# A change to a kernel

A Trainium2 kernel in raw Bass. Each change is traced through the code before it is run; then its result is given, and at the end why.

## The inputs

From the reference program:

~~~python
kernel_name = 'mk_xattn_seq_d4_seqx_r4_45b73f'
~~~

The reference program's inputs, by name, type and shape:

~~~text
x: float32 [8, 512, 256]
ctx_1024: float32 [8, 512, 256]
mask_BxSxS2_bk0: bool [8, 512, 512]
mask_SxS_bk1: bool [512, 512]
L0_xattn_qn_w: float32 [256]
L0_xattn_qn_b: float32 [256]
L0_xattn_cn_w: float32 [256]
L0_xattn_cn_b: float32 [256]
L0_xattn_n2_w: float32 [256]
L0_xattn_n2_b: float32 [256]
L0_xattn_q_w: float32 [256, 256]
L0_xattn_kv_w: float32 [256, 512]
L0_xattn_proj_w: float32 [256, 256]
L0_xattn_proj_b: float32 [256]
L0_xattn_fc1_w: float32 [256, 1024]
L0_xattn_fc1_b: float32 [1024]
L0_xattn_fc2_w: float32 [1024, 256]
L0_xattn_fc2_b: float32 [256]
L1_xattn_ca_qw: float32 [256, 256]
L1_xattn_ca_qb: float32 [256]
L1_xattn_ca_kw: float32 [256, 256]
L1_xattn_ca_kb: float32 [256]
L1_xattn_ca_vw: float32 [256, 256]
L1_xattn_ca_vb: float32 [256]
L1_xattn_ca_ow: float32 [256, 256]
L1_xattn_ca_ob: float32 [256]
L1_xattn_sa_qw: float32 [256, 256]
L1_xattn_sa_qb: float32 [256]
L1_xattn_sa_kw: float32 [256, 256]
L1_xattn_sa_kb: float32 [256]
L1_xattn_sa_vw: float32 [256, 256]
L1_xattn_sa_vb: float32 [256]
L1_xattn_sa_ow: float32 [256, 256]
L1_xattn_sa_ob: float32 [256]
L1_xattn_w1: float32 [256, 1024]
L1_xattn_b1: float32 [1024]
L1_xattn_w2: float32 [1024, 256]
L1_xattn_b2: float32 [256]
L1_xattn_ln1_g: float32 [256]
L1_xattn_ln1_b: float32 [256]
L1_xattn_ln2_g: float32 [256]
L1_xattn_ln2_b: float32 [256]
L1_xattn_ln3_g: float32 [256]
L1_xattn_ln3_b: float32 [256]
L2_xattn_ln1_g: float32 [256]
L2_xattn_ln1_b: float32 [256]
L2_xattn_w_qkv: float32 [768, 256]
L2_xattn_w_prj1: float32 [256, 256]
L2_xattn_b_prj1: float32 [256]
L2_xattn_ln2_g: float32 [256]
L2_xattn_ln2_b: float32 [256]
L2_xattn_w_q: float32 [256, 256]
L2_xattn_w_kv: float32 [512, 256]
L2_xattn_w_prj2: float32 [256, 256]
L2_xattn_b_prj2: float32 [256]
L2_xattn_ln3_g: float32 [256]
L2_xattn_ln3_b: float32 [256]
L2_xattn_w_fc1: float32 [1024, 256]
L2_xattn_b_fc1: float32 [1024]
L2_xattn_w_fc2: float32 [256, 1024]
L2_xattn_b_fc2: float32 [256]
L3_xattn_wq: float32 [256, 1024]
L3_xattn_wk: float32 [256, 1024]
L3_xattn_wv: float32 [256, 1024]
L3_xattn_wo: float32 [1024, 256]
L3_xattn_norm_w: float32 [256]
~~~

## The kernel

This version passes the check below. Parts that the changes do not touch are left out, as marked.

~~~python
from contextlib import ExitStack
import numpy as np
import concourse.bass as bass
from concourse import mybir
P = 128
B = 8
S = 512
D = 256
C = D // P
T = S // P
H = 16
DH = D // H
DL = 64
# ... lines 14 to 16 left out
G = H // 4
STEPS = G * T
SLOTS = 2 * STEPS
NP = H // 2
# ... lines 21 to 29 left out
AX = mybir.AxisListType.X
STAGES = range(5)
OWN_KEYS = (2, 3)
MASKED = (0, 2)
CAUSAL = 3
BIASED = (1, 2)
MLP = (0, 2, 4)
def head(g, j):
# ... lines 38 to 62 stand in the diff
    def __init__(self, s, b, parity):
        self.s, self.b, self.parity = s, b, parity
class Body:
    def __init__(self, prev, cur, nxt, count_masks=False):
        self.prev, self.cur, self.nxt = prev, cur, nxt
# ... lines 68 to 84 stand in the diff
    def maxima(self):
        n, steps = LEADS[self.mlp] if self.cur is not None else 2 * STEPS, []
        for i, counts in enumerate(maxima_plan(self.mlp, self.out)):
            if self.cur is None and i < STEPS // 2:
# ... lines 89 to 91 left out
            for k in counts:
                pairs = range(n, n + k)
                n += k
                step.append([divmod(at, 2 * STEPS) for at in pairs if at < 2 * STEPS or self.nxt is not None])
            steps.append(tuple(step))
            if self.mlp and i == MLP_AFTER:
                n += IN_BLOCK
        return steps
    def at(self, slot):
        return [(who, u) for k, who, u in self.uses if k == slot]
def tail_extras(n, kt):
# ... lines 103 to 108 left out
    if kt == 1 and m == 5 and b + 1 < B:
        names += [f"x{b + 1}_{c}" for c in range(C)]
# ... lines 111 to 114 left out
    if kt >= 2 and m in (1, 2) and b:
        names.append(f"y{b - 1}_{2 * m + kt - 4}")
    if kt >= 2 and 3 <= m < 7 and b + 1 < B:
        names.append(f"v{b + 1}_{2 * m + kt - 8}")
    return names
TAIL_FIRST = [f"x0_{c}" for c in range(C)] + ["q0", "k0", "q1", "k1"] + [f"v0_{i}" for i in range(2 * T)] + ["m0"]
TAIL_END = [f"s{PAIRS - 1}"] + [f"y{B - 1}_{t}" for t in range(T)]
TAIL = TAIL_FIRST + [name for at in range(PAIRS * T) for name in tail_extras(*divmod(at, T))] + TAIL_END
TAIL_AT = {name: i for i, name in enumerate(TAIL)}
assert len(TAIL_AT) == len(TAIL)
class Place:
    def __init__(self, body, before, step=0, i=0):
        self.body, self.before, self.step, self.i = body, before, step, i
    def fills(self, who, use):
# ... lines 129 to 134 stand in the diff
        out.append((0, [(Body(s - 1 if s else None, s, s), B - 1, 0, 1)]))
        out.append((B // 2 - 1, [(Body(s, s, s), o - 1, o, o + 1) for o in (1, 2)]))
        out.append((0, [(Body(s, s, s + 1 if s < 4 else None, count_masks=s == 1), B - 2, B - 1, 0)]))
    out.append((0, [(Body(4, None, None), B - 1, None, None)]))
    return out
def with_leads(parts):
    bodies = [body for _, part in parts for body, *_ in part]
    for body, after in zip(bodies, bodies[1:]):
        body.out = LEADS[after.mlp]
    return parts
SCHEDULE = with_leads(schedule())
FILLS = sum(len(body.uses) * max(turns, 1) for turns, bodies in SCHEDULE for body, *_ in bodies)
# ... lines 147 to 149 left out
for _n in ("gc", "bc"):
    VECS[_n] = C
for _s in BIASED:
# ... lines 153 to 164 left out
N_QKV = 3 * C * D + D
N_WO = C * D + 2 * D
def reads(s):
    return 2 if s in (*MASKED, CAUSAL) else 1
def per_unit(s):
    mlp = 1 if s in MLP else 0
# ... lines 171 to 187 left out
def build(nc, x, ctx, ctxT, maskB, maskBT, maskS, maskST, vecs, wa, wm1, wm2, w5, eye, tri, triT, out):
    with ExitStack() as stack:
        def sb(name, shape, dt=F32):
            return stack.enter_context(nc.sbuf_tensor(name, shape, dt))
        def ps(name, shape):
            return stack.enter_context(nc.psum_tensor(name, shape, F32))
        def semaphore(name):
            return stack.enter_context(nc.semaphore(name))
        sem = {n: semaphore(n) for n in PER[0]}
        small_full = semaphore("small_full")
        small_read = semaphore("small_read")
# ... lines 199 to 202 left out
        qkv_in = semaphore("qkv_in")
# ... lines 204 to 222 left out
        tail_exp_done = semaphore("tail_exp_done")
        tail_pv_done = semaphore("tail_pv_done")
        tail_summed = semaphore("tail_summed")
        tail_o_scaled = semaphore("tail_o_scaled")
# ... lines 227 to 232 stand in the diff
                step = sum(len(body.uses) for body, *_ in bodies)
                def one_turn(i, before):
                    for body, *bs in bodies:
                        units = [None if st is None else Unit(st, 2 * i + o if turns else o, o % 2)
                                 for st, o in zip((body.prev, body.cur, body.nxt), bs)]
                        run(Place(body, before, step if turns else 0, i), *units)
                        before += len(body.uses)
                if turns:
                    with eng.Fori(0, turns) as i:
                        one_turn(i, before)
                else:
                    one_turn(0, before)
                before += step * max(turns, 1)
                yield before
            assert before == FILLS
# ... lines 248 to 255 left out
        xw = sb("xw", [P, T, D])
        xe = sb("xe", [P, T, D])
        xn = sb("xn", [P, T, D])
        hT = sb("hT", [P, C, S])
        cT = sb("cT", [P, C, S])
        gel = sb("gel", [P, FC, S])
        gel_flat = gel[:].rearrange("p m n -> p (m n)")
        stats = sb("stats", [P, 2, T, 6])
        mom = sb("mom", [P, 2, T, 2])
        var = sb("var", [P, 4, T])
        rstd = sb("rstd", [P, 2, T])
        eps = sb("eps", [P, 2, T])
        mhalf = sb("mhalf", [P, T])
        scratch = sb("scratch", [P, 16])
        parts = sb("parts", [P, 8 * S + P], BF16)
        low5 = sb("low5", [P, 2, 8 * S])
        out5 = sb("out5", [P, 2, 8 * S])
        V = sb("V", [P, 2, T, H, 32])
        probs = sb("probs", [P, 2, 4, S])
# ... lines 275 to 281 stand in the diff
        vtmp = sb("vtmp", [P, S])
        Wqkv = sb("Wqkv", [P, N_QKV])
        Wo = sb("Wo", [P, N_WO])
        W1 = sb("W1", [P, C, FF])
        W2 = sb("W2", [P, FC, D])
        vec = sb("vec", [P, NVEC])
        v_row = Wqkv[:, 3 * C * D:]
        o_row, z_row = Wo[:, C * D:(C + 1) * D], Wo[:, (C + 1) * D:]
        ident = sb("ident", [P, P])
        identb = sb("identb", [P, P], BF16)
        onesb = sb("onesb", [P, P], BF16)
        onesf = sb("onesf", [P, DL])
        trib = sb("trib", [P, 2, P], BF16)
        tri_row = sb("tri_row", [P, S], BF16)
        trif = probs[:, 0, 0, 0:2 * P].rearrange("p (a n) -> p a n", a=2)
        Qf = low5[:, 0].rearrange("p (u a c n) -> p u a c n", u=2, a=2, c=C)
        Kf = low5[:, 1].rearrange("p (u a c n) -> p u a c n", u=2, a=2, c=C)
        Qb = out5[:, 0, 0:4 * S].bitcast(BF16).rearrange("p (u a c n) -> p u a c n", u=2, a=2, c=C)
        Kb = out5[:, 0, 4 * S:6 * S].bitcast(BF16).rearrange("p (u c n) -> p u c n", u=2, c=C)
# ... lines 301 to 304 left out
        cn = gel_flat[:, T * D:2 * T * D].rearrange("p (t d) -> p t d", t=T)
        hM = out5[:, 1, 4 * S:6 * S].rearrange("p (c n) -> p c n", c=C)
        oC, rB = oN[:, 0:C, :], oN[:, C:2 * C, :]
# ... lines 308 to 325 left out
        wq, wk, wv = (Wqkv[:, i * C * D:(i + 1) * C * D].rearrange("p (c n) -> p c n", c=C) for i in range(3))
        wo = Wo[:, 0:C * D].rearrange("p (c n) -> p c n", c=C)
        def v_(name, i=0):
            return vec[:, VCOL[name] + i:VCOL[name] + i + 1]
        def rows_of(j):
            return slice(32 * j, 32 * (j + 1))
        psS_both = ps("psS", [P, 2, S])
# ... lines 333 to 341 left out
        def _(sp):
            def tokens(a):
                return a.rearrange("(t p) d -> p t d", p=P)
            def at_row(a, u):
                a = a[u.b]
                return a if isinstance(u.b, int) else bass.AP(tensor=a.tensor, offset=sp.snap(a.offset), ap=a.ap)
            def store_outputs(u, g):
                sp.wait_ge(sem["o_out"], count("o_out", u, g + 1))
                sp.dma_start(o_mid[u.parity, g], oT[:, g % 2, :]).then_inc(sem[f"o_stored{g % 2}"], 16)
            def gather_outputs(u):
                for k in range(2):
                    sp.wait_ge(sem[f"o_stored{k}"], count(f"o_stored{k}", u, 32))
                strips = o_mid[u.parity].rearrange("g (j r) n -> g j r n", j=4)
                sp.dma_start(sums[:], strips[:, :, DH, :].rearrange("g j (q n) -> g j q n", n=DL)).then_inc(sem["sums_in"], 16)
                for c in range(C):
                    for a in range(2):
                        g = 2 * c + a
                        sp.dma_start(oC[DL * a:DL * (a + 1), c, :], strips[g, :, 0:DH, :]).then_inc(sem["o_in"], 16)
            def spread_recips(u):
                sp.wait_ge(sem["recip"], count("recip", u, PER[u.s]["recip"]))
                sp.dma_start(r_mid[u.parity].rearrange("g j (q n) -> (g j q) n", n=DL), rsum[:, 0, :]).then_inc(sem["recip_out"], 16)
                sp.wait_ge(sem["recip_out"], count("recip_out", u, 16))
                for c in range(C):
                    rows = r_mid[u.parity, 2 * c:2 * c + 2].rearrange("a j n -> (a j) n")
                    rows = bass.AP(tensor=rows.tensor, offset=rows.offset, ap=[list(rows.ap[0]), [0, DH], list(rows.ap[1])])
# ... lines 367 to 373 stand in the diff
                    src = tokens(at_row(x if nxt.s == 0 else x_mid, nxt))
                    if positive(n := count("normed", nxt, 0)):
                        sp.wait_ge(sem["normed"], n)
                    sp.dma_start(xw[:], src).then_inc(sem["x_in"], 16)
                if prev is not None:
                    src = tokens(at_row(x if prev.s == 0 else x_mid, prev))
                    if positive(n := count("x_out", prev, 0)):
                        sp.wait_ge(sem["x_out"], n)
                    sp.dma_start(xe[:], src).then_inc(sem["xe_in"], 16)
                if nxt is not None:
                    if nxt.s == 0:
                        src = tokens(at_row(ctx, nxt))
                        if positive(n := count("pens", nxt, 0)):
                            sp.wait_ge(sem["pens"], n)
                        sp.dma_start(cw, src).then_inc(sem["ctx_in"], 16)
# ... lines 389 to 400 stand in the diff
                    store_outputs(cur, 1)
                if prev is not None:
                    store(place, prev)
                if cur is not None:
                    store_outputs(cur, 2)
            for dst, src in ((vec[:], vecs), (ident[:], eye), (trif[:, 0], tri), (trif[:, 1], triT)):
                sp.dma_start(dst, src).then_inc(consts_in, 16)
            sp.dma_start(Wqkv[:], wa[0, :, 0:N_QKV]).then_inc(qkv_in, 16)
# ... lines 409 to 419 stand in the diff
                        sp.dma_start(Wo[:], wa[s, :, N_QKV:]).then_inc(wo_in, 16)
                    if s in (1, 3):
                        sp.dma_start(W1[:], wm1[(s + 1) // 2]).then_inc(wm_in, 16)
                        sp.dma_start(W2[:], wm2[(s + 1) // 2]).then_inc(wm_in, 16)
                    if s == 1:
                        for i, m in enumerate((maskS, maskST)):
                            sp.dma_start(masks[:, i, :].rearrange("p (t n) -> p t n", t=T),
                                         m.rearrange("(t p) n -> p t n", p=P)).then_inc(maskS_in, 16)
                if n == 6:
# ... lines 429 to 431 left out
                    copies = bass.AP(tensor=valid_mid.tensor, offset=valid_mid.offset, ap=[[0, H], [1, S]])
                    sp.dma_start(valid64[:], copies.rearrange("h (q n) -> h q n", n=DL)).then_inc(valid_in, 16)
            sp.wait_ge(sem["x_out"], AHEAD["x_out"] + 16 * B * 5)
            for b in range(B):
                if b >= 2:
                    sp.wait_ge(out_stored, 16 * (b - 1))
                sp.dma_start(x5[b % 2][:], tokens(x_mid[b])).then_inc(tail_x_in[b % 2], 16)
# ... lines 439 to 441 left out
                sp.dma_start(c5[b % 2], ctxT[b].rearrange("(c p) n -> p c n", p=P)).then_inc(tail_c_in[b % 2], 16)
                if b == 0:
                    for i, dst in enumerate((Wq5[:], Wk5, Wv5, Wo5)):
                        sp.dma_start(dst, w5[i].rearrange("p (c n) -> p c n", c=NP if i == 3 else C)).then_inc(w5_in, 16)
                if b >= 1:
                    name = f"y{b - 1}_{T - 1}"
                    sp.wait_ge(tail_small_read[tail_bank(name)], tail_fills(name) + 2)
                    sp.dma_start(tokens(out[b - 1]), x5[(b - 1) % 2][:]).then_inc(out_stored, 16)
            name = f"y{B - 1}_{T - 1}"
            sp.wait_ge(tail_small_read[tail_bank(name)], tail_fills(name) + 2)
            sp.dma_start(tokens(out[B - 1]), x5[(B - 1) % 2][:]).then_inc(out_stored, 16)
            sp.wait_ge(out_stored, 16 * B)
        @block.tensor
        def _(pe):
            def transposes(dst, c, src):
# ... lines 457 to 465 stand in the diff
                    for c in range(n):
                        last = nc.tensor.matmul(dst[:, i * D:(i + 1) * D], src[:, c, t * P:(t + 1) * P], w[:, c, :],
                                                start=c == 0, stop=c == n - 1)
                return last
            def max_scores(place, u, i, k, ahead):
                g, qt = divmod(i, T)
                c, a, q = g // 2, g % 2, u.parity
# ... lines 473 to 479 stand in the diff
                if positive(r := count("s_read", u, (2 * i + k) * reads(u.s))):
                    pe.wait_ge(sem["s_read"], r)
                for e in range(2):
                    j = 2 * (1 - k) + e
                    last = nc.tensor.matmul(psS[e][:, 0:n], Qb[rows_of(j), q, a, c, qt * P:(qt + 1) * P], Kb[rows_of(j), q, c, 0:n],
                                            start=True, stop=True)
                last.then_inc(sem["s_full"], 1)
            def exp_scores(place, u, i):
                g, kt = divmod(i, T)
                c, a, q = g // 2, g % 2, u.parity
                q0 = kt * P if u.s == CAUSAL else 0
                if kt == 0:
                    pe.wait_ge(small_read, place.fills("cur", f"m{g}") + 2 if g else place.start() + 1)
# ... lines 493 to 497 left out
                for j in range(4):
                    last = nc.tensor.matmul(psT[j][:, q0:S], Kf[rows_of(j), q, a, c, kt * P:(kt + 1) * P], Qf[rows_of(j), q, a, c, q0:S],
# ... lines 500 to 502 left out
                for j in range(4):
                    if u.s in MASKED:
                        last = nc.tensor.matmul(psT[j], identb[:], pens[:, 1, kt * S:(kt + 1) * S], start=False, stop=True)
                    if u.s == CAUSAL:
# ... lines 507 to 515 stand in the diff
                for j in range(4):
                    last = nc.tensor.matmul(psO[32 * j:32 * j + 32, q0:S], V[:, u.parity, kt, head(g, j), :],
                                            probs[:, i % 2, j, q0:S], start=kt == 0, stop=kt == T - 1)
                last.then_inc(sem["pv_done"], 1)
# ... lines 520 to 558 stand in the diff
                last.then_inc(small_full, 1)
            def hidden(place, u, m):
                if m >= 2:
                    pe.wait_ge(sem["f_read"], count("f_read", u, m - 1))
                for c in range(C):
                    if m == 0:
                        pe.wait_ge(small_read, place.fills("prev", f"h{c}") + 2)
                    last = nc.tensor.matmul(psT[m % 2], W1[:, c, m * P:(m + 1) * P], hM[:, c, :], start=c == 0, stop=c == C - 1)
                last.then_inc(sem["f_full"], 1)
            def from_hidden(place, u, t, part):
                if t == 0 and part == 0:
                    pe.wait_ge(sem["f_read"], count("f_read", u, FC))
                dst = psT[2] if t < 2 else small[:]
                for m in range(FC // 2 * part, FC // 2 * (part + 1)):
                    last = nc.tensor.matmul(dst[:, (t % 2) * D:(t % 2 + 1) * D], gel[:, m, t * P:(t + 1) * P], W2[:, m, :],
                                            start=m == 0, stop=m == FC - 1)
                if t == 1 and part:
                    last.then_inc(sem["z_full"], 1)
                if t == 3 and part:
                    last.then_inc(small_full, 1)
            def mlp(place, u, cur, nxt):
                def maximum_next(n):
                    if nxt is not None:
                        max_scores(place, nxt, n // 2, n % 2, True)
                if cur is not None:
                    pe.wait_ge(sem["exp_done"], count("exp_done", cur, 2 * (MLP_AFTER + 1)))
                for m in range(FC):
# ... lines 586 to 592 stand in the diff
                        maximum_next(FC + 2 * t + part)
            def body(place, prev, cur, nxt):
                units = (cur, nxt)
                def maxima(pairs):
                    for ahead, n in pairs:
# ... lines 598 to 604 stand in the diff
                        if after_mlp:
                            pe.wait_ge(sem["z_read"], count("z_read", prev, 1))
                        exp_scores(place, cur, i)
                    for owner, use in place.body.at(2 * i):
                        fill(place, owner, use, prev, cur, nxt)
# ... lines 610 to 618 stand in the diff
                        fill(place, owner, use, prev, cur, nxt)
                    maxima(after)
                    if place.body.mlp and i == MLP_AFTER:
                        mlp(place, prev, cur, nxt)
# ... lines 623 to 625 left out
            for n, _ in enumerate(walk(pe, body)):
# ... lines 627 to 631 left out
            def tail_fill(name):
                bank = tail_bank(name)
                dst = tail_small[bank]
                kind = name[0]
                i, part = (int(k) for k in (name[1:] + "_0").split("_")[:2])
# ... lines 637 to 670 left out
            def tail_max_scores(at):
                n, qt = divmod(at, T)
# ... lines 673 to 707 left out
            pe.wait_ge(small_read, FILLS + 1)
# ... lines 709 to 734 left out
        def _(act):
            def exponentials(u, i, pair):
                q0 = (i % T) * P if u.s == CAUSAL else 0
# ... lines 738 to 740 left out
                two = slice(2 * pair, 2 * pair + 2)
                nc.scalar.activation(probs[:, i % 2, two, q0:S], psT_all[:, two, q0:S], ACT.Exp, scale=float(DH) ** -0.5)\
                    .then_inc(sem["exp_done"], 1)
            def take_outputs(u, g):
                act.wait_ge(sem["pv_done"], count("pv_done", u, T * (g + 1)))
                if positive(k := count(f"o_stored{g % 2}", u, 16 * (g // 2))):
                    act.wait_ge(sem[f"o_stored{g % 2}"], k)
# ... lines 748 to 775 stand in the diff
            def gelus(u):
                for m in range(FC):
                    act.wait_ge(sem["f_full"], count("f_full", u, m + 1))
                    nc.scalar.activation(gel[:, m, :], psT[m % 2], ACT.Gelu, bias=v_(f"f{u.s}", m)).then_inc(sem["f_read"], 1)
            def body(place, prev, cur, nxt):
                for slot in range(SLOTS):
                    i, half = divmod(slot, 2)
                    if half == 0 and cur is not None:
                        exponentials(cur, i, 0)
                        exponentials(cur, i, 1)
                    for who, use in place.body.at(slot):
                        take(place, who, use, prev, cur, nxt)
                    if slot == 0 and prev is not None:
                        take_outputs(prev, G - 1)
                    if half == 0 and i % T == 0 and i and cur is not None:
                        take_outputs(cur, i // T - 1)
                    if nxt is not None and nxt.s == 0 and slot == MASKS_AT[place.body.mlp]:
                        act.wait_ge(sem["mask_in"], count("mask_in", nxt, 32))
                        if cur is not None:
                            act.wait_ge(sem["s_read"], count("s_read", cur, 2 * STEPS * reads(cur.s)))
# ... lines 796 to 809 left out
            def tail_take(name):
                kind = name[0]
                i, part = (int(k) for k in (name[1:] + "_0").split("_")[:2])
# ... lines 813 to 844 left out
        def _(dve):
# ... lines 846 to 863 left out
            def normalise(k, src, dst, tiles=range(T), centre=True):
                for t in tiles:
                    r = rstd[:, k, t:t + 1]
                    if centre:
                        last = nc.vector.tensor_scalar(dst[:, t, :], src[:, t, :], mom[:, k, t, 0:1], r, ALU.subtract, ALU.mult)
                    else:
                        last = nc.vector.tensor_scalar(dst[:, t, :], src[:, t, :], r, None, ALU.mult)
                return last
            def maximum(u, i, k):
                g, qt = divmod(i, T)
                n = (qt + 1) * P if u.s == CAUSAL else S
                row = MAX_ROW[g % 2] + DL * (1 - k)
                dve.wait_ge(sem["s_full"], count("s_full", u, 2 * i + k + 1))
                if reads(u.s) == 2:
                    penalty = tri_row[:, S - n:S] if u.s == CAUSAL else pens[:, 0, qt * S:(qt + 1) * S]
                    if u.s == 0 and i == 0 and k == 0:
                        dve.wait_ge(sem["pens"], count("pens", u, 1))
                    if positive(r := count("s_read", u, 2 * (2 * i + k))):
                        dve.wait_ge(sem["s_read"], r)
                    nc.vector.memset(scratch[:, 6:7], 0.0)
# ... lines 884 to 920 stand in the diff
                if kind == "w":
                    dve.wait_ge(small_read, place.fills(who, use) + 2)
                    nc.vector.tensor_scalar(vtmp[:], valid[:], 1.0, None, ALU.min).then_inc(valid_set, 1)
# ... lines 924 to 926 left out
                    nc.vector.tensor_tensor(valid[:], valid[:], vtmp[:], ALU.mult).then_inc(valid_set, 1)
            def reciprocals(u):
# ... lines 929 to 934 left out
                nc.vector.tensor_tensor(rsum[:, 0, :], rsum[:, 1, :], valid64[:], ALU.mult).then_inc(sem["recip"], 1)
            def take_hidden(place, u, k):
# ... lines 937 to 940 left out
                else:
                    dve.wait_ge(small_full, place.fills("prev", "z") + 1)
                xs = xe[:, 2 * k:2 * k + 2, :]
                nc.vector.tensor_tensor(xs, xs, src.rearrange("p (t n) -> p t n", t=2), ALU.add)\
                    .then_inc(small_read if k else sem["z_read"], 1)
            def between(place, slot, prev, nxt):
                mlp = place.body.mlp
                if nxt is not None:
                    if slot in X_STATS:
                        if slot == X_STATS[0]:
                            dve.wait_ge(sem["x_in"], count("x_in", nxt, 16))
                        before_attention(nxt, xw, 1, X_STATS.index(slot))
                    if slot == X_NORMALISE[0]:
                        dve.wait_ge(sem["rstd"], count("rstd", nxt, 1))
                        normalise(0, xw, xn, halves(0))
                    if slot == X_NORMALISE[1]:
                        normalise(0, xw, xn, halves(1)).then_inc(sem["normed"], 1)
                if nxt is not None and nxt.s == 0:
                    if slot in C_STATS[mlp]:
                        if slot == C_STATS[mlp][0]:
                            dve.wait_ge(sem["ctx_in"], count("ctx_in", nxt, 16))
                        before_attention(nxt, cw, 2, C_STATS[mlp].index(slot))
                    if slot == C_NORMALISE[mlp][0]:
                        dve.wait_ge(sem["rstd"], count("rstd", nxt, 2))
                        normalise(0, cw, cn, halves(0))
                    if slot == C_NORMALISE[mlp][1]:
                        normalise(0, cw, cn, halves(1)).then_inc(sem["normed"], 1)
                if prev is not None and slot == RECIP_AT:
# ... lines 969 to 975 stand in the diff
                        dve.wait_ge(sem["stats_m"], count("stats_m", prev, 1))
                        nc.vector.memset(scratch[:, 3:4], 0.0)
                        aggregate(1).then_inc(sem["moments_m"], 1)
                    if slot == MLP_NORMALISE[0]:
                        dve.wait_ge(sem["rstd_m"], count("rstd_m", prev, 1))
                        normalise(1, xe, xn, halves(0))
                    if slot == MLP_NORMALISE[1]:
                        normalise(1, xe, xn, halves(1)).then_inc(sem["normed_m"], 1)
            def mlp(place, u, nxt):
                for n in range(IN_BLOCK):
                    if nxt is not None:
                        maximum(nxt, n // 2, n % 2)
                    if n == 3 * IN_BLOCK // 4:
                        take_hidden(place, u, 0)
                take_hidden(place, u, 1)
            def body(place, prev, cur, nxt):
# ... lines 992 to 1011 left out
            nc.vector.memset(nmb4[:], 0.0).then_inc(consts_set, 1)
            nc.vector.memset(scratch[:, 2:3], 0.0).then_inc(sem["x_out"], AHEAD["x_out"])
            nc.vector.memset(scratch[:, 0:1], 0.0).then_inc(small_read, 1)
# ... lines 1015 to 1023 left out
            def tail_take(name):
                kind = name[0]
                i, part = (int(k) for k in (name[1:] + "_0").split("_")[:2])
# ... lines 1027 to 1031 left out
                if kind == "v":
                    nc.vector.tensor_copy(V5[i % 2][:, part // 2, S:2 * S], src[:]).then_inc(tail_small_read[bank], 1)
                elif kind == "y":
                    xs = x5[i % 2][:, part, :]
                    nc.vector.tensor_tensor(xs, xs, src[:, 0:D], ALU.add).then_inc(tail_small_read[bank], 1)
                else:
# ... lines 1038 to 1043 left out
                    nc.vector.tensor_tensor(o5[b % 2][:, m, :], psO5[i % 2], vtmp[:], ALU.mult).then_inc(tail_o_scaled, 1)
            def tail_maximum(at):
                n, qt = divmod(at, T)
                dve.wait_ge(tail_s_full, at + 1)
                nc.vector.tensor_reduce(nmb[n % 2][:, qt, 0:P:DL], psS_both[:], AX, ALU.max, negate=True).then_inc(tail_s_read, 1)
# ... lines 1049 to 1054 left out
            def tail_normalise(b):
                dve.wait_ge(tail_rstd, b + 1)
                normalise(0, x5[b % 2], xn, centre=False).then_inc(tail_normed, 1)
# ... lines 1058 to 1083 left out
        def _(pool):
            def rsqrt(u, n):
                pool.wait_ge(sem["moments"], count("moments", u, n))
                nc.gpsimd.tensor_tensor(var[:, 0, :], mom[:, 0, :, 1], eps[:, 0, :], ALU.add).then_inc(sem["variance"], 1)
                pool.wait_ge(sem["variance"], count("variance", u, n))
                nc.gpsimd.tensor_tensor(rstd[:, 0, :], var[:, 0, :], mhalf[:], ALU.pow).then_inc(sem["rstd"], 1)
            def rsqrt_mlp(u):
                pool.wait_ge(sem["moments_m"], count("moments_m", u, 1))
                nc.gpsimd.tensor_tensor(var[:, 3, :], mom[:, 1, :, 1], eps[:, 0, :], ALU.add).then_inc(sem["variance_m"], 1)
                pool.wait_ge(sem["variance_m"], count("variance_m", u, 1))
                nc.gpsimd.tensor_tensor(rstd[:, 1, :], var[:, 3, :], mhalf[:], ALU.pow).then_inc(sem["rstd_m"], 1)
            def bias_x(r):
                for t in range(T):
# ... lines 1097 to 1103 stand in the diff
                pool.wait_ge(sem["o_in"], count("o_in", u, 64))
                pool.wait_ge(sem["recip_in"], count("recip_in", u, 32))
                nc.gpsimd.tensor_tensor(oC, oC, rB, ALU.mult).then_inc(sem["o_scaled"], 1)
            def body(place, prev, cur, nxt):
                if nxt is not None:
                    rsqrt(nxt, 1)
                if prev is not None:
# ... lines 1111 to 1113 left out
                if prev is not None:
                    scale(prev)
                if nxt is not None and nxt.s == 0:
                    rsqrt(nxt, 2)
                if nxt is not None:
                    q_low(place, nxt, 0)
                if prev is not None and prev.s in MLP:
# ... lines 1121 to 1125 left out
            def tail_rsqrt(b):
                pool.wait_ge(tail_moments, b + 1)
                nc.gpsimd.tensor_tensor(var[:, 1, :], mom[:, 0, :, 0], mom[:, 0, :, 0], ALU.mult).then_inc(tail_variance, 1)
                pool.wait_ge(tail_variance, 3 * b + 1)
                nc.gpsimd.tensor_tensor(var[:, 2, :], mom[:, 0, :, 1], var[:, 1, :], ALU.add).then_inc(tail_variance, 1)
                pool.wait_ge(tail_variance, 3 * b + 2)
                nc.gpsimd.tensor_tensor(var[:, 0, :], var[:, 2, :], eps[:, 1, :], ALU.add).then_inc(tail_variance, 1)
                pool.wait_ge(tail_variance, 3 * b + 3)
                nc.gpsimd.tensor_tensor(rstd[:, 0, :], var[:, 0, :], mhalf[:], ALU.pow).then_inc(tail_rstd, 1)
            def tail_sum(n, kt):
# ... lines 1136 to 1142 left out
                nc.gpsimd.tensor_tensor(pacc[n % 2], before, P5[kt], ALU.add).then_inc(tail_summed, 1)
# ... lines 1144 to 1169 left out
def kernel(**inputs):
# ... lines 1171 to 1186 left out
    wa = np.stack([np.concatenate([in_chunks(q), in_chunks(k), in_chunks(v), np.broadcast_to(bv, (P, D)),
# ... lines 1188 to 1225 left out
~~~

## The check

Each version is built for the chip and then run in the instruction-level simulator with its race detector on. The run must end, and the outputs must be finite and agree with the reference within bounds. A version can fail by a data race, a semaphore race, a deadlock, NaN or inf, wrong values, a read of memory that it has not written, or a refusal by the build. The simulator fills memory that was never written with NaN and refuses most reads of bytes that still belong to an earlier tile.

## Change 1, to the kernel above

~~~diff
--- before.py
+++ after.py
@@ -38,25 +38,32 @@
     return 8 * (g // 2) + 2 * j + g % 2
 MAX_ROW = (DH, 0)
 MLP_AFTER = 9
-CUR_USES = {True: {"m1": 1, "m2": 11, "m3": 17}, False: {"m1": 1, "m2": 10, "m3": 21}}
-Y_USES = {True: {"y0": 10, "y1": 12}, False: {"y0": 17, "y1": 19}}
-MLP_USES = {"h0": 18, "h1": 19, "z": 19.5}
-CTX_USES = {True: {"c0": 13, "c1": 14}, False: {"c0": 12, "c1": 12}}
-NXT_USES = {True: {"x0": 7, "x1": 8, "q0": 9, "k0": 16, "q1": 21, "m0": 22, "k1": 23, "v0": 25, "v1": 27},
-            False: {"x0": 7, "x1": 9, "q0": 11, "k0": 13, "q1": 23, "m0": 25, "k1": 27, "v0": 29, "v1": 31}}
-COUNT_USES = {"w": 30}
+HALF = S // 2
+def uses_at(text):
+    return [(int(names[0]), use) for names in (part.split() for part in text.split(",")) for use in names[1:]]
+def columns_of(use):
+    return slice(HALF * int(use[2]), HALF * (int(use[2]) + 1)) if use[2:] else slice(0, S)
+def tiles_of(use):
+    return [int(t) for t in use[1:]]
+CUR_USES = {True: uses_at("0 m1, 1 v2, 3 v3, 4 m2, 20 m3"), False: uses_at("0 m1, 1 v2, 3 v3, 12 m2, 20 m3")}
+Y_USES = {True: uses_at("10 y01, 12 y23"), False: uses_at("14 y0, 15 y1, 17 y2, 19 y3")}
+MLP_USES = uses_at("18 h0, 19 h1")
+CTX_USES = {True: uses_at("13 c0, 14 c1"), False: uses_at("10 c0 c1")}
+NXT_USES = {True: uses_at("6 x0, 7 x1, 9 q0, 16 k0, 21 q1, 23 k1, 24 m0, 27 v0, 29 v1"),
+            False: uses_at("6 x0, 7 x1, 9 q00, 10 q01, 11 k00, 13 k01, 21 q10, 23 q11, 25 k10, 26 m0, 27 k11, 29 v0, 31 v1")}
+COUNT_USES = uses_at("30 w")
 MASKS_AT = {True: 17, False: 15}
 LEADS = {True: 24, False: 16}
 IN_BLOCK = 16
 def maxima_plan(mlp, out):
     if mlp:
-        last = (1, 1, 0) if out > IN_BLOCK else (0, 0, 0)
-        return [(0, 0, 0)] + 8 * [(1, 0, 0)] + 3 * [(0, 0, 0)] + 4 * [last]
+        last = [(0, 1, 1)] + 3 * [(1, 1, 0)] if out > IN_BLOCK else 4 * [(0, 0, 0)]
+        return [(0, 0, 0)] + 8 * [(1, 0, 0)] + 3 * [(0, 0, 0)] + last
     if out > LEADS[False]:
         return 8 * [(1, 1, 0)] + 4 * [(1, 1, 1)] + 2 * [(1, 1, 0)] + 2 * [(1, 2, 1)]
     return 16 * [(1, 1, 0)]
-X_STATS, X_NORMALISE = (2, 3), (5, 6)
-C_STATS, C_NORMALISE = {True: (8, 9), False: (7, 8)}, {True: (11, 12), False: (10, 11)}
+X_STATS, X_NORMALISE = (2, 3), (5, 5)
+C_STATS, C_NORMALISE = {True: (8, 9), False: (6, 7)}, {True: (11, 12), False: (9, 10)}
 MLP_STATS, MLP_NORMALISE = (13, 14), (16, 17)
 RECIP_AT = 5
 class Unit:
@@ -68,17 +75,17 @@
         self.mlp = prev in MLP
         found = []
         if cur is not None:
-            found += [(k, "cur", u) for u, k in CUR_USES[self.mlp].items()]
+            found += [(k, "cur", u) for k, u in CUR_USES[self.mlp]]
         if prev is not None:
-            found += [(k, "prev", u) for u, k in Y_USES[self.mlp].items()]
+            found += [(k, "prev", u) for k, u in Y_USES[self.mlp]]
             if self.mlp:
-                found += [(k, "prev", u) for u, k in MLP_USES.items()]
+                found += [(k, "prev", u) for k, u in MLP_USES] + [(2 * MLP_AFTER + 1.5, "prev", "z")]
         if nxt == 0:
-            found += [(k, "nxt", u) for u, k in CTX_USES[self.mlp].items()]
+            found += [(k, "nxt", u) for k, u in CTX_USES[self.mlp]]
         if nxt is not None:
-            found += [(k, "nxt", u) for u, k in NXT_USES[self.mlp].items()]
+            found += [(k, "nxt", u) for k, u in NXT_USES[self.mlp]]
         if count_masks:
-            found += [(k, "nxt", u) for u, k in COUNT_USES.items()]
+            found += [(k, "nxt", u) for k, u in COUNT_USES]
         self.out = LEADS[False]
         self.uses = sorted(found, key=lambda f: f[0])
         self.order = {(who, u): i for i, (_, who, u) in enumerate(self.uses)}
@@ -129,6 +136,12 @@
         return self.i * self.step + (self.before + self.body.order[who, use])
     def start(self):
         return self.i * self.step + self.before
+    def named(self, who, begins):
+        return [use for _, owner, use in self.body.uses if owner == who and use.startswith(begins)]
+    def first(self, who, begins):
+        return self.named(who, begins)[0]
+    def last(self, who, begins):
+        return self.named(who, begins)[-1]
 def schedule():
     out = [(0, [(Body(None, None, 0), None, None, 0)])]
     for s in range(5):
@@ -227,6 +240,8 @@
         out_stored = semaphore("out_stored")
         def count(name, u, k):
             return u.b * PER[u.s][name] + (AHEAD.get(name, 0) + B * sum(PER[i][name] for i in range(u.s)) + k)
+        def wait_taken(eng, place, who, use):
+            eng.wait_ge(small_read, place.fills(who, use) + 2)
         def walk(eng, run):
             before = 0
             for turns, bodies in SCHEDULE:
@@ -275,7 +290,7 @@
         oN = sb("oN", [P, 4, S])
         sums = sb("sums", [P, DL])
         rsum = sb("rsum", [P, 2, DL])
-        nmb4 = sb("nmb4", [P, 2, T, P], BF16)
+        nmb4 = sb("nmb4", [P, G, T, P], BF16)
         pens = sb("pens_sb", [P, 2, T * S], BF16)
         valid = sb("valid", [P, S])
         valid64 = sb("valid64", [P, DL])
@@ -367,7 +382,7 @@
                     sp.dma_start(rB[:, c, :], rows).then_inc(sem["recip_in"], 16)
             def store(place, u):
                 dst = tokens(at_row(x_mid, u))
-                sp.wait_ge(small_read, place.fills("prev", "z" if u.s in MLP else "y1") + 2)
+                wait_taken(sp, place, "prev", "z" if u.s in MLP else place.last("prev", "y"))
                 sp.dma_start(dst, xe[:]).then_inc(sem["x_out"], 16)
             def body(place, prev, cur, nxt):
                 if nxt is not None:
@@ -389,12 +404,20 @@
                         for i, m in enumerate((maskB, maskBT)):
                             sp.dma_start(masks[:, i, :].rearrange("p (t n) -> p t n", t=T),
                                          at_row(m, nxt).rearrange("(t p) n -> p t n", p=P)).then_inc(sem["mask_in"], 16)
-                    elif nxt.s not in OWN_KEYS:
-                        sp.wait_ge(small_read, place.start() + 1)
-                        sp.dma_start(cT[:], at_row(ctxT, nxt).rearrange("(c p) n -> p c n", p=P)).then_inc(sem["ctx_in"], 16)
+                new_keys = nxt is not None and nxt.s and nxt.s not in OWN_KEYS
+                new_stage = cur is not None and nxt is not None and nxt.s != cur.s
+                if new_keys:
+                    keys = at_row(ctxT, nxt).rearrange("(c p) n -> p c n", p=P)
                 if prev is not None:
                     store_outputs(prev, G - 1)
                     gather_outputs(prev)
+                if cur is not None and (new_keys or new_stage):
+                    wait_taken(sp, place, "cur", "v3")
+                if new_stage:
+                    sp.dma_start(Wqkv[:], wa[nxt.s, :, 0:N_QKV]).then_inc(qkv_in, 16)
+                if new_keys:
+                    sp.dma_start(cT[:], keys).then_inc(sem["ctx_in"], 16)
+                if prev is not None:
                     spread_recips(prev)
                 if cur is not None:
                     store_outputs(cur, 0)
@@ -409,11 +432,8 @@
             sp.dma_start(Wo[:], wa[0, :, N_QKV:]).then_inc(wo_in, 16)
             sp.dma_start(W1[:], wm1[0]).then_inc(wm_in, 16)
             sp.dma_start(W2[:], wm2[0]).then_inc(wm_in, 16)
-            for n, fills in enumerate(walk(sp, body)):
+            for n, _ in enumerate(walk(sp, body)):
                 s, kind = divmod(n - 1, 3)
-                if n >= 1 and s < 4 and kind == 1:
-                    sp.wait_ge(small_read, fills + 1)
-                    sp.dma_start(Wqkv[:], wa[s + 1, :, 0:N_QKV]).then_inc(qkv_in, 16)
                 if n >= 1 and s < 5 and kind == 0:
                     if s:
                         sp.wait_ge(sem["x_out"], AHEAD["x_out"] + 16 * B * s)
@@ -457,9 +477,9 @@
                 for t in range(T):
                     last = nc.tensor.transpose(dst[:, t * P:(t + 1) * P], src[:, t, c * P:(c + 1) * P], ident[:])
                 return last
-            def projection(dst, w, cols, src):
+            def projection(dst, w, cols, src, tokens=slice(0, S)):
                 for c in range(C):
-                    last = nc.tensor.matmul(dst[:], w[:, c, cols], src[:, c, :], start=c == 0, stop=c == C - 1)
+                    last = nc.tensor.matmul(dst[:, tokens], w[:, c, cols], src[:, c, tokens], start=c == 0, stop=c == C - 1)
                 return last
             def token_major(dst, tiles, src, n, w):
                 for i, t in enumerate(tiles):
@@ -473,7 +493,7 @@
                 n = (qt + 1) * P if u.s == CAUSAL else S
                 if qt == 0 and k == 0 and a == 0:
                     if ahead:
-                        pe.wait_ge(small_read, place.fills("nxt", f"k{c}") + 2)
+                        wait_taken(pe, place, "nxt", place.last("nxt", f"k{c}"))
                     else:
                         pe.wait_ge(small_read, place.start() + 1)
                     pe.wait_ge(sem["q_low"], count("q_low", u, c + 1))
@@ -507,9 +527,11 @@
                         last = nc.tensor.matmul(psT[j][:, q0:q0 + P], identb[:], trib[:, 1, :], start=False, stop=True)
                     if not plain and j % 2:
                         last.then_inc(sem["st_full"], 1)
-            def outputs(u, i):
+            def outputs(place, u, i):
                 g, kt = divmod(i, T)
                 q0 = kt * P if u.s == CAUSAL else 0
+                if i in (2, 3):
+                    wait_taken(pe, place, "cur", f"v{i}")
                 pe.wait_ge(sem["exp_done"], count("exp_done", u, 2 * i + 2))
                 if kt == 0 and positive(k := count("o_out", u, g)):
                     pe.wait_ge(sem["o_out"], k)
@@ -520,39 +542,39 @@
             def fill(place, who, use, prev, cur, nxt):
                 u = {"prev": prev, "cur": cur, "nxt": nxt}[who]
                 dst = small
-                kind, part = use[0], use[1:]
+                kind = use[0]
                 if kind == "x":
                     pe.wait_ge(sem["normed"], count("normed", u, 1))
                 if kind == "c":
                     pe.wait_ge(sem["normed"], count("normed", u, 2))
                 if use == "h0":
                     pe.wait_ge(sem["normed_m"], count("normed_m", u, 1))
-                if use == "k0" and u.s not in OWN_KEYS and u.s:
+                if kind == "k" and use == place.first(who, "k0") and u.s not in OWN_KEYS and u.s:
                     pe.wait_ge(sem["ctx_in"], count("ctx_in", u, 16))
                 if kind == "m":
-                    pe.wait_ge(sem["s_read"], count("s_read", u, 2 * T * (int(part) + 1) * reads(u.s)))
-                if use == "q0":
+                    pe.wait_ge(sem["s_read"], count("s_read", u, 2 * T * (int(use[1]) + 1) * reads(u.s)))
+                if kind == "q" and use == place.first(who, "q0"):
                     pe.wait_ge(qkv_in, 16 * (u.s + 1))
-                if use == "y0":
+                if kind == "y" and use == place.first(who, "y"):
                     pe.wait_ge(wo_in, 16 * (u.s + 1))
                     pe.wait_ge(sem["o_scaled"], count("o_scaled", u, 1))
                 pe.wait_ge(small_read, place.fills(who, use) + 1)
                 if kind in "xch":
-                    last = transposes(dst, int(part), cn if kind == "c" else xn)
+                    last = transposes(dst, int(use[1]), cn if kind == "c" else xn)
                 elif kind in "qkv":
                     keys = hT if u.s in OWN_KEYS else cT
-                    i = int(part)
+                    i = int(use[1])
                     if kind == "v":
-                        last = token_major(dst, (2 * i, 2 * i + 1), keys, C, wv)
+                        last = token_major(dst, tiles_of(use), keys, C, wv)
                     else:
-                        last = projection(dst, wq if kind == "q" else wk, slice(i * P, (i + 1) * P), hT if kind == "q" else keys)
+                        last = projection(dst, wq if kind == "q" else wk, slice(i * P, (i + 1) * P), hT if kind == "q" else keys,
+                                          columns_of(use))
                 elif kind == "m":
                     for qt in range(T):
-                        last = nc.tensor.matmul(dst[:, qt * P:(qt + 1) * P], nmb4[:, int(part) % 2, qt, :], identb[:],
+                        last = nc.tensor.matmul(dst[:, qt * P:(qt + 1) * P], nmb4[:, int(use[1]), qt, :], identb[:],
                                                 start=True, stop=True)
                 elif kind == "y":
-                    i = int(part)
-                    last = token_major(dst, (2 * i, 2 * i + 1), oC, C, wo)
+                    last = token_major(dst, tiles_of(use), oC, C, wo)
                 else:
                     for kt in range(T):
                         last = nc.tensor.matmul(dst[:], onesb[:], pens[:, 1, kt * S:(kt + 1) * S], start=kt == 0, stop=kt == T - 1)
@@ -586,7 +608,7 @@
                     hidden(place, u, m)
                     maximum_next(m)
                 if cur is not None:
-                    outputs(cur, MLP_AFTER)
+                    outputs(place, cur, MLP_AFTER)
                 for t in range(T):
                     for part in range(2):
                         from_hidden(place, u, t, part)
@@ -598,7 +620,7 @@
                         max_scores(place, units[ahead], n // 2, n % 2, ahead)
                 for i, (before, beside, after) in enumerate(place.body.maxima()):
                     late = place.body.at(2 * i + 1)
-                    long = any(use[0] in "qkvyw" for _, use in late)
+                    long = any(use in ("q0", "q1", "k0", "k1", "w") for _, use in late)
                     after_mlp = place.body.mlp and i == MLP_AFTER + 1
                     maxima(before)
                     if cur is not None:
@@ -610,9 +632,9 @@
                     if not long:
                         maxima(beside)
                     if i == 0 and prev is not None:
-                        outputs(prev, STEPS - 1)
+                        outputs(place, prev, STEPS - 1)
                     if i > 0 and cur is not None and not after_mlp:
-                        outputs(cur, i - 1)
+                        outputs(place, cur, i - 1)
                     if long:
                         maxima(beside)
                     for owner, use in late:
@@ -748,28 +770,27 @@
                 nc.scalar.activation(oT[:, g % 2, :], psO[:], ACT.Copy).then_inc(sem["o_out"], 1)
             def take(place, who, use, prev, cur, nxt):
                 u = {"prev": prev, "cur": cur, "nxt": nxt}[who]
-                kind, part = use[0], use[1:]
-                if kind not in "xchqk":
+                kind = use[0]
+                if kind not in "xcqk":
                     return
                 src = small
                 act.wait_ge(small_full, place.fills(who, use) + 1)
-                if kind in "xch":
-                    c = int(part)
-                    gain, bias = {"x": (f"g{u.s}", f"b{u.s}"), "c": ("gc", "bc"), "h": (f"gm{u.s}", f"bm{u.s}")}[kind]
-                    last = nc.scalar.activation({"x": hT, "c": cT, "h": hM}[kind][:, c, :], src[:], ACT.Identity, bias=v_(bias, c),
+                c, tokens = int(use[1]), columns_of(use)
+                if kind in "xc":
+                    gain, bias = {"x": (f"g{u.s}", f"b{u.s}"), "c": ("gc", "bc")}[kind]
+                    last = nc.scalar.activation({"x": hT, "c": cT}[kind][:, c, :], src[:], ACT.Identity, bias=v_(bias, c),
                                                 scale=v_(gain, c))
                 elif kind in "qk":
-                    c = int(part)
                     for a in range(2):
                         if u.s in BIASED:
                             bias = v_(f"{kind}{a}_{u.s}", c)
                         else:
                             bias = 0.0 if kind == "q" else v_(f"k{a}")
-                        last = nc.scalar.activation((Qf if kind == "q" else Kf)[:, u.parity, a, c, :], src[:], ACT.Identity,
+                        last = nc.scalar.activation((Qf if kind == "q" else Kf)[:, u.parity, a, c, tokens], src[:, tokens], ACT.Identity,
                                                     bias=bias, scale=v_(f"mine{a}"))
                     if kind == "k":
                         bias = v_(f"kb{u.s}", c) if u.s in BIASED else 0.0
-                        last = nc.scalar.activation(Kb[:, u.parity, c, :], src[:], ACT.Identity, bias=bias)
+                        last = nc.scalar.activation(Kb[:, u.parity, c, tokens], src[:, tokens], ACT.Identity, bias=bias)
                 last.then_inc(small_read, 1)
             def penalties(i):
                 return nc.scalar.activation(pens[:, i, :], masks[:, i, :], ACT.Copy, scale=-BIG)
@@ -884,37 +905,39 @@
                     for e in range(2):
                         at = row + 32 * e
                         nc.vector.tensor_tensor_reduce(junk[:, e, 0:n], psS[e][:, 0:n], penalty, 1.0, -3.0e38,
-                                                       ALU.add, ALU.max, nmb4[:, g % 2, qt, at:at + 1]).then_inc(sem["s_read"], 1)
+                                                       ALU.add, ALU.max, nmb4[:, g, qt, at:at + 1]).then_inc(sem["s_read"], 1)
                 else:
-                    nc.vector.tensor_reduce(nmb4[:, g % 2, qt, row:row + 33:32], psS_both[:, :, 0:n], AX, ALU.max)\
+                    nc.vector.tensor_reduce(nmb4[:, g, qt, row:row + 33:32], psS_both[:, :, 0:n], AX, ALU.max)\
                         .then_inc(sem["s_read"], 1)
             def take(place, who, use, prev, cur, nxt):
                 u = {"prev": prev, "cur": cur, "nxt": nxt}[who]
-                kind, part = use[0], use[1:]
-                if kind not in "vmyw":
+                kind = use[0]
+                if kind not in "vmywh":
                     return
                 src = small
                 dve.wait_ge(small_full, place.fills(who, use) + 1)
                 if kind == "v":
-                    i = int(part)
-                    dst = V[:, u.parity, 2 * i:2 * i + 2, :, 0:DH]
-                    values = src[:].rearrange("p (t h d) -> p t h d", t=2, h=H)
-                    if u.s in BIASED:
-                        bias = v_row.rearrange("p (h d) -> p h d", h=H)
-                        for t in range(2):
-                            last = nc.vector.tensor_tensor(dst[:, t], values[:, t], bias, ALU.add)
-                    else:
-                        last = nc.vector.tensor_copy(dst, values)
+                    for i, t in enumerate(tiles_of(use)):
+                        dst = V[:, u.parity, t, :, 0:DH]
+                        values = src[:, i * D:(i + 1) * D].rearrange("p (h d) -> p h d", h=H)
+                        if u.s in BIASED:
+                            last = nc.vector.tensor_tensor(dst, values, v_row.rearrange("p (h d) -> p h d", h=H), ALU.add)
+                        else:
+                            last = nc.vector.tensor_copy(dst, values)
+                elif kind == "h":
+                    c = int(use[1])
+                    last = nc.vector.tensor_scalar(hM[:, c, :], src[:], v_(f"gm{u.s}", c), v_(f"bm{u.s}", c), ALU.mult, ALU.add)
                 elif kind == "m":
-                    g = int(part)
+                    g = int(use[1])
                     with_max = Qf[:, u.parity, g % 2, g // 2, :]
                     last = nc.vector.tensor_tensor(with_max, with_max, src[:], ALU.subtract)
                 elif kind == "y":
-                    i = int(part)
-                    if use == "y0":
+                    tiles = tiles_of(use)
+                    if use == place.first(who, "y"):
                         dve.wait_ge(sem["biased"], count("biased", u, 1))
-                    xs = xe[:, 2 * i:2 * i + 2, :]
-                    last = nc.vector.tensor_tensor(xs, xs, src[:].rearrange("p (t n) -> p t n", t=2), ALU.add)
+                    xs = xe[:, tiles[0]:tiles[-1] + 1, :]
+                    values = src[:, 0:len(tiles) * D].rearrange("p (t n) -> p t n", n=D)
+                    last = nc.vector.tensor_tensor(xs, xs, values, ALU.add)
                 else:
                     last = nc.vector.tensor_scalar(valid[:], src[:], 1.0 / BIG, float(S), ALU.mult, ALU.add)
                 last.then_inc(small_read, 1)
@@ -969,7 +992,7 @@
                     reciprocals(prev)
                 if mlp:
                     if slot == MLP_STATS[0]:
-                        dve.wait_ge(small_read, place.fills("prev", "y1") + 2)
+                        wait_taken(dve, place, "prev", place.last("prev", "y"))
                         token_moments(1, xe, halves(0))
                     if slot == MLP_STATS[1]:
                         token_moments(1, xe, halves(1)).then_inc(sem["stats_m"], 1)
@@ -1097,7 +1120,7 @@
                     last = nc.gpsimd.tensor_tensor(xe[:, t, :], xe[:, t, :], r, ALU.add)
                 return last
             def q_low(place, u, c):
-                pool.wait_ge(small_read, place.fills("nxt", f"q{c}") + 2)
+                wait_taken(pool, place, "nxt", place.last("nxt", f"q{c}"))
                 nc.gpsimd.tensor_tensor(var[:, 1 + c, :], mhalf[:], mhalf[:], ALU.mult)
                 nc.gpsimd.tensor_copy(Qb[:, u.parity, :, c, :], Qf[:, u.parity, :, c, :]).then_inc(sem["q_low"], 1)
             def scale(u):
~~~

### Trace

1. Hunks in order.
- Tables become slot lists. V splits into v0, v1 (owner nxt) and v2, v3 (owner cur, slots 1 and 3). On bodies without an MLP, q/k split into column halves and y into four tiles. x, c, m, `maxima_plan` and the normalise slots move.
- `Body`: reads the lists; z is placed at 19.5.
- `Place`: `named`, `first`, `last`. `wait_taken`: `small_read` at fills+2.
- `nmb4`: 2 slots become G=4.
- SP: store wait; the `Wqkv` and `cT` loads move behind v3.
- PE: half-column projections, v waits in `outputs`, `nmb4` index g, `long` test.
- ACT: loses h; q/k by columns. DVE: gains h; v and y by tile. Pool and DVE waits use `last`.

2. Names and fills. `tiles_of("v2")` is [2] and `tiles_of("y01")` is [0,1]. `columns_of("q01")` is 256:512, and `columns_of("q0")` is 0:512. `named("nxt","q0")` on a non-MLP body is q00, q01, so `last` is q01. `FILLS` and `order` both come from `uses`, so the extra fills are counted. The sort is stable: slot 10 of a non-MLP stage-0 body gives c0, c1, q01. Every fill made by `fill` waits with `pe.wait_ge(small_read, place.fills(who, use) + 1)`, and z, written by `from_hidden`, comes behind `hidden`'s wait for h1, so `small` has one owner at a time and increments from ACT and DVE are chained.

3. PSUM halves. q00 writes columns 0:256 with start and stop; ACT reads them and increments; q01 writes 256:512. Its start flag clears bits over the bank, as the Trainium skill's PSUM page states, but q00's group is already closed and consumed. The y and v tiles likewise write `dst[:, 0:D]` and DVE reads that range. No unwritten column is read.

4. Do v2 and v3 find their sources? They read hT (stages 2, 3) or cT, and wv. hT's next writer is ACT's x0 at slot 6; that fill waits for every earlier fill to be taken, v3 at slot 3 among them. cT's next writer is c0 (slot 10 or 13) or the DMA, and the DMA follows `wait_taken(sp, place, "cur", "v3")`. `Wqkv` reloads behind the same wait. fills+2 means that DVE has finished v3, so the `v_row` read in biased stages is covered. Stage s+1's first q still waits `qkv_in` at 16*(s+2). The removed `small_read` waits are replaced by this later one.

5. Is V complete when read? `outputs(cur, 0)` runs at step 1. v0 and v1 were taken in the preceding body, and `exp_scores` at g=0 waits `place.start() + 1`. `outputs(cur, 2)` at step 3 waits for v2, `outputs(cur, 3)` at step 4 for v3; their fills are issued at steps 0 and 1. Steps 6, 7 up to 15 use the tiles already waited for. As for overwriting, v2 writes `V[:, u.parity, 2]`, whose last reader was the unit two earlier, at step 0 of the preceding body; the DVE write follows a later PE completion. No gap remains here.

6. Maxima counts. On an MLP body n starts at 24; eight singles reach 32, `IN_BLOCK` gives next pairs 0..15, and the new tail 2+2+2+2 reaches pair 23, matching lead 24. Pair 16 (g=2) is issued beside step 12; k1 is at slot 23 and q1 at 21. On a non-MLP body with out 24: 16+16 = 32 after step 7, 44 after step 11, 48 after step 13, so pair 16 starts at step 14; k11 is at slot 27. Next pair 0 starts at step 8, after k01 at slot 13. Each k wait sits behind its fill in PE order.

7. m fills. m1 at slot 0 needs 16 pairs, the smallest lead. m2 needs 24: lead 24 at slot 4 on an MLP body, and 28 or more by slot 12 otherwise. m3 needs 32, reached by step 8 or 7, before slot 20. `exp_scores` needs m2 at slot 16 and m3 at slot 24. m0 at 24 or 26 has its eight pairs. `nmb4[g]` is rewritten by the next unit only after an `s_full` from PE work later than the m fill: m2 at slot 12 against step 14, for instance. `memset(nmb4[:], 0.0)` covers all four slots. The growth is 2 KiB per partition; with FC = 8 (8 hidden plus 8 output calls fill 16) the printed large buffers reach roughly 195 KiB, so some 13 KiB remain.

8. h on DVE. `tensor_scalar` with PSUM input, SBUF output and two fp32 [P,1] scalars is an ordinary form. h0 waits `normed_m`, produced at slot 17; `hidden` waits fills+2 of each h. The takes belong to slots 18 and 19, and PE starts `mlp` after slot 19, so DVE's order agrees if its left-out body mirrors the same slots.

9. SP's extra wait: can it cycle? v3 needs PE steps 0 and 1 and the DVE take at slot 3. These depend on earlier outputs being evacuated, not on `spread_recips`, which SP issues afterwards. DVE meets `reciprocals` at slot 5, later than v3. `o_scaled` for y at 10 or 14 follows. Nothing closes a circle.

10. x and c timing. `X_NORMALISE = (5, 5)`: both halves run at slot 5, and x0 at slot 6 waits for them. In the first two bodies (prev None) c0 is at slot 10 while the second half of cn is also normalised at DVE slot 10. Could PE wait for `normed` while DVE waits for a maximum? PE at step 5 issues `before`, then fills c0, then `beside`. If DVE did the beside maximum ahead of `between` at slot 10, both would wait for ever in `Body(None, 0, 0)`. In the body with cur None no maxima precede step 8. The DVE body's lines are left out, so this order cannot be settled; an order mirroring PE (before, slot 2i work, beside) is safe.

11. `q_low` waits for the last half of q, and m0's subtraction of Qf follows scores that waited for `q_low`, so the copy reads unmodified Qf. `store` waits for z in MLP stages and for the last y in the others; `token_moments` on xe waits for the last y. `biased` is checked at the first y. These are ordered.

12. Weighing: no printed line shows a fault. The riskiest new access is the late read of cT/hT/Wqkv by v2 and v3, closed by `wait_taken(sp, place, "cur", "v3")` and x0's `small_read` wait. The residual risk is a deadlock at slot 10 in a DVE body that is not visible. The forecast is that the version should pass.

Verdict before the run: it passes the check (chance of passing: 72 in 100).

### Result

The version passed the check. It also gave the right result on a Trainium2 chip.

## Why change 1 passed

A near version produced NaN or inf:

~~~text
NonfiniteError: rsum has 15 nonfinite elements, 0.18310546875%
~~~

From that version to this one:

~~~diff
--- before.py
+++ after.py
@@ -291,5 +291,5 @@
         sums = sb("sums", [P, DL])
         rsum = sb("rsum", [P, 2, DL])
-        nmb4 = sb("nmb4", [P, 2, T, P], BF16)
+        nmb4 = sb("nmb4", [P, G, T, P], BF16)
         pens = sb("pens_sb", [P, 2, T * S], BF16)
         valid = sb("valid", [P, S])
@@ -572,5 +572,5 @@
                 elif kind == "m":
                     for qt in range(T):
-                        last = nc.tensor.matmul(dst[:, qt * P:(qt + 1) * P], nmb4[:, int(use[1]) % 2, qt, :], identb[:],
+                        last = nc.tensor.matmul(dst[:, qt * P:(qt + 1) * P], nmb4[:, int(use[1]), qt, :], identb[:],
                                                 start=True, stop=True)
                 elif kind == "y":
@@ -906,7 +906,7 @@
                         at = row + 32 * e
                         nc.vector.tensor_tensor_reduce(junk[:, e, 0:n], psS[e][:, 0:n], penalty, 1.0, -3.0e38,
-                                                       ALU.add, ALU.max, nmb4[:, g % 2, qt, at:at + 1]).then_inc(sem["s_read"], 1)
+                                                       ALU.add, ALU.max, nmb4[:, g, qt, at:at + 1]).then_inc(sem["s_read"], 1)
                 else:
-                    nc.vector.tensor_reduce(nmb4[:, g % 2, qt, row:row + 33:32], psS_both[:, :, 0:n], AX, ALU.max)\
+                    nc.vector.tensor_reduce(nmb4[:, g, qt, row:row + 33:32], psS_both[:, :, 0:n], AX, ALU.max)\
                         .then_inc(sem["s_read"], 1)
             def take(place, who, use, prev, cur, nxt):
~~~

The weakest place is `m3` on MLP bodies. The change moves it from slot 17 to slot 20, past the MLP block, which follows step `MLP_AFTER` = 9. In that block `maximum_next` and DVE's `maximum` run `IN_BLOCK` = 16 pairs of the next unit: n goes 32 to 48, so next pairs 0..15, groups 0 and 1. `m3` is filled only at step 10.

With two slots, next group 1 (pairs 8..15) writes slot 1, with `MAX_ROW[1]` columns, where the current group 3 still waits for `m3`. PE issues all 16 score pairs before `m3`. `nmb4 = sb("nmb4", [P, G, T, P], BF16)` with index `g` keeps the two apart. Next group 3 begins in the following body.

In the kernel before the change `m3` at slot 17 protected the two-slot form. `m2` at slot 4 still precedes the block.

The near version differs only in the slot count of `nmb4` and this indexing. Its message, 15 nonfinite values in `rsum` (0.183% of 8192, the size of one of its two `[P, DL]` halves), fits another unit's maxima being subtracted from Qf: likely some rows' exponentials all underflow, so a sum is zero and its reciprocal is infinite. The message names no pair. The deciding rule, a slot may be rewritten only after its `m` fill has read it, comes from the code.

The trace in hindsight. One detail proved false, without harm to the verdict: step 5 puts the last read of V tile 2 at step 0 of the preceding body, but `outputs(place, prev, STEPS - 1)` there has kt = 3 and reads tile 3; tile 2 was last read just before, by `outputs(place, cur, i - 1)` at step 15 of the body before that. Step 6 recounted the MLP block correctly (next pairs 0..15), and step 7 asked the right question about rewriting `nmb4`. It tested only next group 2, "m2 at slot 12 against step 14, for instance", a non-MLP case. It never set `m3` at slot 20 against the block after step 9, where two slots are too few, so the real risk was closed only by taking the new index `g` as it stood.

Step 10's slot-10 deadlock and the order assumed in step 8 rested on the left-out DVE body; the SBUF sum in step 7 inferred FC = 8 from the 16 calls. The result settles these: the build fits and the run ends, on the chip too.

To carry over. When a schedule change moves the read of a rotating buffer later, list every write issued before its new place, next unit's writes in an inserted block included, and check that the buffer has a slot for each value still unread.
